# A change to a kernel

A Trainium2 kernel in raw Bass. Each change is traced through the code before it is run; then its result is given, and at the end why.

## The inputs

The reference program's inputs, by name, type and shape:

~~~text
L0_attn_x: float32 [2, 2048, 256]
L0_attn_W_qkv: float32 [256, 768]
L0_attn_W_out: float32 [256, 256]
L0_ffn_ln1_g: float32 [256]
L0_ffn_ln1_b: float32 [256]
L0_ffn_Wqkv: float32 [256, 768]
L0_ffn_Wproj: float32 [256, 256]
L0_ffn_ln2_g: float32 [256]
L0_ffn_ln2_b: float32 [256]
L0_ffn_Wgate: float32 [256, 8]
L0_ffn_W1: float32 [8, 256, 1024]
L0_ffn_b1: float32 [8, 1024]
L0_ffn_W2: float32 [8, 1024, 256]
L0_ffn_b2: float32 [8, 256]
L1_attn_Wq: float32 [256, 512]
L1_attn_Wk: float32 [256, 512]
L1_attn_Wv: float32 [256, 512]
L1_attn_Wo: float32 [512, 256]
L1_ffn_kernel: float32 [256, 256]
L1_ffn_bias: float32 [256]
L1_ffn_a: float32 [256, 16]
L1_ffn_b: float32 [16, 256]
~~~

## The kernel

This version passes the check below. Parts that the changes do not touch are left out, as marked.

~~~python
import concourse.bass as bass
from concourse import mybir
import itertools
from contextlib import ExitStack
F32 = mybir.dt.float32
F16 = mybir.dt.float16
BF16 = mybir.dt.bfloat16
U32 = mybir.dt.uint32
ALU = mybir.AluOpType
ACT = mybir.ActivationFunctionType
AX = mybir.AxisListType
P = 128
B, T, D, H = 2, 2048, 256, 16
GROUPS = 8
HG = 4
QB = 512
NQB = T // QB
NKC = T // P
MSHIFT = 2.0 ** 15
# ... lines 20 to 22 left out
MASK = -1.0e30
# ... lines 24 to 36 left out
    def sb(self, name, shape, dt):
        return self.stack.enter_context(self.nc.sbuf_tensor(f"{self.tag}_{name}", shape, dt))
    def ps(self, name, shape, dt=F32):
        return self.stack.enter_context(self.nc.psum_tensor(f"{self.tag}_{name}", shape, dt))
    def sem(self, name):
        if self.reuse:
            self.sems.append(self.nc.alloc_semaphore(name=f"{self.tag}_{name}"))
            return self.sems[-1]
        return self.stack.enter_context(self.nc.semaphore(f"{self.tag}_{name}"))
# ... lines 46 to 50 left out
    units = [(g, u) for g in range(GROUPS) for u in ((0, 1, 2, 3) if g == 0 else (3, 2, 1, 0) if g == GROUPS - 1 else (2, 0, 3, 1))]
    place = {unit: n for n, unit in enumerate(units)}
    ahead, late, count = [], None, {}
    for unit in units:
        g, u = unit
        n = 0
        for qt in range(4):
# ... lines 58 to 73 left out
    pairs = [(s, part) for s in steps for part in range(parts)]
# ... lines 75 to 80 left out
    exp_end, pv_end, row_at = [], [], {}
    at = n_item = n_pair = n_quad = of_unit = 0
# ... lines 83 to 92 left out
        unit, kc = pairs[n_pair][0]
# ... lines 94 to 176 left out
    for dst, src, r in ((qt, q_hi, 0), (kt, k_hi, 0), (qt, q_lo, 1), (kt, k_hi, 1), (qt, q_hi, 2), (kt, k_lo, 2)):
# ... lines 178 to 187 left out
        self.cleared, self.ready = c.sem("masks_cleared"), c.sem("masks_ready")
# ... lines 189 to 199 left out
def narrow_attention(nc, tag, C, q_hi, q_lo, k_hi, k_lo, v, out, q_first, k_first, first_ld, masks, A, heads, kv_sum, kvd):
    hd = 16
    st_slots, S_SLOTS = 2, 3
    K = 3 * hd
# ... lines 204 to 206 left out
    units, body, _ = narrow_schedule()
    place_of = {unit: n for n, unit in enumerate(units)}
    quads_done, done = {}, 0
    for ev in body:
# ... lines 211 to 215 left out
    QK_LOADS = 6 * heads_down * 16
    with Ctx(nc, tag, reuse=True) as c:
        QT = [q_first, c.sb("qT1", [P, across, T], F16)]
        KT = [k_first, c.sb("kT1", [P, across, T], F16)]
        V = [c.sb(f"v{k}", [P, NKC, HG * 32], F32) for k in range(2)]
        probs = c.sb("probs", [P, RING, HG, QB], F32)
        part = c.sb("part", [P, 2, 4 * HG, NQB], F32)
        rowmax = c.sb("rowmax", [P, 2, 4 * HG], F32)
        shift = c.sb("shift", [P, 2, 4 * HG, 2], F16)
        strip = c.sb("strip", [2 * HG, 2, QB], F16)
# ... lines 226 to 230 left out
        qk_ld = [c.sem(f"qk_ld{k}") for k in range(2)]
# ... lines 232 to 238 left out
        shift_ready = c.sem("shift_ready")
        strip_ready = c.sem("strip_ready")
        row_ready = [c.sem(f"row_ready{k}") for k in range(2)]
# ... lines 242 to 248 left out
        base = narrow_rows
# ... lines 250 to 374 left out
        def _(pe):
# ... lines 376 to 417 left out
            for ev in body:
# ... lines 419 to 447 left out
                elif ev[0] == "PV":
                    _, (g, u), kc = ev
                    off = max(0, kc - 4 * u) * P
                    last = kc == 4 * u + 3
# ... lines 452 to 465 left out
def summed_sets(u, last=False):
# ... lines 467 to 469 left out
class Slots:
    def __init__(self, units):
        self.set_of, self.role, self.slot, self.before, self.add_of = [], [], [], [], []
        self.first, self.last = [], []
        user, heads, others = {}, 0, 0
        for g, u in units:
            for size in summed_sets(u, (g, u) == units[-1]):
                self.first.append(len(self.slot))
                for role in range(size):
                    if role == 0:
                        slot, heads = heads % 3, heads + 1
                    else:
                        slot, others = 3 + others % 3, others + 1
                    quad = len(self.slot)
                    self.set_of.append(len(self.first) - 1)
                    self.role.append(role)
                    self.slot.append(slot)
                    self.before.append(user.get(slot))
# ... lines 488 to 500 stand in the diff
            for h in range(HG):
                for j in range(u + 1):
                    ahead.append(("S", unit, qt, h, j, QB if j < u else (qt + 1) * P))
# ... lines 504 to 513 left out
    last_of = {unit[0]: n for n, (unit, kc) in enumerate(steps)}
    COLUMN, SWITCH, BUSY = 0.417, 95, 1e15
    TURN = ((300.0, 600), (1300.0, 250), (2000.0, 600))
    pe = dve = act = pool = 0.0
# ... lines 518 to 524 stand in the diff
    made = 0.0
    body, due = [], []
    def turn_sums(until):
        nonlocal dve
        while due and due[0][0] <= until:
            when, unit, part = due.pop(0)
# ... lines 531 to 561 left out
        unit, kc = steps[n_pair // HG]
        first = ahead[at][1] if ahead[at][0] == "S" else ahead[at - 1][1]
        return place[first] + of_unit / count[first] - place[unit] - kc / (4 * unit[1] + 4)
    while at < len(ahead) or n_quad < len(steps) or len(sum_end) < len(slots.first):
# ... lines 566 to 651 left out
        else:
# ... lines 653 to 658 left out
            if steps[last_set][1] == 4 * s[0][1] + 3:
                due.extend((pe + wait, s[0], part) for part, (wait, _) in enumerate(TURN))
                free[1] = BUSY
    turn_sums(1e18)
    return units, body, (pe, dve, act, pool)
class Carried:
# ... lines 665 to 671 stand in the diff
                  for t in (self.q, self.k) for y in range(2)]
    def load_group(self, eng, C, qk, v, n):
# ... lines 674 to 680 stand in the diff
                              ).then_inc(self.group_ld, 16)
# ... lines 682 to 688 stand in the diff
                      ).then_inc(self.a_ld[k], 16)
    FINISH_PARTS = 1 + NQB
    def load_finish(self, eng, W, att, n):
        if n:
            self.load_value(eng, att, n - 1)
        else:
            eng.dma_start(self.w, W["Wo"].rearrange("(g p) n -> p g n", p=P)).then_inc(self.w_ld, 16)
def wide_attention(nc, tag, C, q_hi, q_lo, k_hi, k_lo, v, out, W, carried, turned, share, x_all, g_all, result):
# ... lines 697 to 699 left out
    ST_SLOTS, S_SLOTS = 3, 3
    K = 3 * hd
    units, body, _ = wide_schedule()
    items = sum(ev[0] in ("S", "T") for ev in body)
    place_of = {unit: n for n, unit in enumerate(units)}
    quads_done, sums_done, counts = {}, {}, [0, 0]
    for ev in body:
# ... lines 707 to 712 left out
    slots = Slots(units)
    last_unit = {g: [x for x in units if x[0] == g][-1] for g in range(GROUPS)}
    QK_LOADS = 6 * 16
    with Ctx(nc, tag) as c:
        QT = [carried.q, c.sb("qT1", [P, HG, T], F16)]
        KT = [carried.k, c.sb("kT1", [P, HG, T], F16)]
        V = [carried.v, c.sb("v1", [P, NKC, HG * 32], F32)]
        probs = c.sb("probs", [P, 6, HG, QB], F32)
        part = c.sb("part", [P, 2, 4 * HG, NQB], F32)
        rowmax = c.sb("rowmax", [P, 2, 4 * HG], F32)
        shift = c.sb("shift", [P, 2, 4 * HG, 2], F16)
        nothing = c.sb("nothing", [P, 4 * HG], F32)
        strip = c.sb("strip", [2 * HG, 2, QB], F16)
        later = c.sb("later", [P, QB], BF16)
# ... lines 727 to 732 left out
        qk_ld = [c.sem(f"qk_ld{k}") for k in range(2)]
        v_ld = [c.sem(f"v_ld{k}") for k in range(2)]
        const_ld = c.sem("const_ld")
        cleared = c.sem("cleared")
        later_ready = c.sem("later_ready")
# ... lines 738 to 742 left out
        shift_ready = c.sem("shift_ready")
        strip_ready = c.sem("strip_ready")
        row_ready = [c.sem(f"row_ready{k}") for k in range(2)]
# ... lines 746 to 758 left out
        def load(eng, g, n):
            k = g % 2
            if n < 6:
                r = n // 2
                dst, src = (QT, KT)[n % 2], (q_hi, k_hi, q_lo, k_hi, q_hi, k_lo)[n]
                eng.dma_start(dst[k][r * hd:(r + 1) * hd, :, :], src[g].rearrange("h d t -> d h t")).then_inc(qk_ld[k], 16)
            else:
                part = slice(NKC // 2 * (n - 6), NKC // 2 * (n - 5))
                eng.dma_start(V[k][:, part, :], v[g][:, part, :]).then_inc(v_ld[k], 16)
        LOADS, EVERY = 8, 4
        @block.sync
        def _(sp):
# ... lines 771 to 777 stand in the diff
                sp.wait_ge(scaled, t + 1)
                sp.dma_start(out[g, :, u * QB:(u + 1) * QB], otile[:, t % 2, :]).then_inc(out_stored[t % 2], 16)
                issued[t % 2] += 16
            for ev in body:
# ... lines 782 to 785 left out
                    if ended[0][1] == 5:
                        store(ended.pop(0)[0])
# ... lines 788 to 799 stand in the diff
                        loaded += 1
                    group, loaded = ev[1][0] + 2, 0
                    sp.wait_ge(pv_done, quads_done[ev[1]])
                    if group == GROUPS:
                        for k in range(2):
                            sp.wait_ge(out_stored[k], issued[k])
                elif ev[0] == "ST":
                    pairs += 1
                    if pairs % EVERY == 0 and group:
                        if loaded < (LOADS if group < GROUPS else Carried.FINISH_PARTS):
                            sp.wait_ge(st_ready, pairs)
# ... lines 811 to 818 left out
            for k in range(2):
                sp.wait_ge(out_stored[k], 16 * (len(units) // 2))
# ... lines 821 to 829 left out
        def _(pool):
            pool.memset(later[:, :], 0.0).then_inc(cleared, 1)
            pool.wait_ge(cleared, 1)
            pool.affine_select(out=later[:, QB - P:QB], in_=later[:, QB - P:QB], compare_op=ALU.is_ge, fill=MASK,
                               base=0, pattern=[[-1, P]], channel_multiplier=1).then_inc(later_ready, 1)
# ... lines 835 to 858 left out
        def _(act):
# ... lines 860 to 866 left out
            for ev in body:
# ... lines 868 to 875 left out
                if h == 0 and old is not None:
                    if slots.role[old] == 0:
                        act.wait_ge(sum_done, slots.set_of[old] + 1)
                    else:
                        act.wait_ge(add_done, slots.add_of[old])
                    act.wait_ge(pv_done, old + 1)
                act.wait_ge(st_ready, n + 1)
                act.activation(probs[:, slots.slot[quad], h, off:QB], st_ps[n % ST_SLOTS][:, off:QB],
                               ACT.Exp, scale=EXP_SCALE).then_inc(exp_done, 1)
# ... lines 885 to 887 left out
            while ended:
                evict(ended.pop(0))
# ... lines 890 to 895 stand in the diff
                if ev[0] == "S":
# ... lines 897 to 904 stand in the diff
                                                 accum_out=part[:, w % 2, qt * HG + h, j:j + 1]
                                                 ).then_inc(item_free, 1)
                    else:
                        dve.tensor_reduce(part[:, w % 2, qt * HG + h, j:j + 1],
                                          s_ps[n % S_SLOTS][:, 0:width], AX.X, ALU.max).then_inc(item_free, 1)
                    n += 1
                elif ev[0] == "M":
# ... lines 912 to 921 left out
                    dve.scalar_tensor_tensor(out=shift[:, b, :, 1], in0=rowmax[:, b, :],
                                             scalar=-1.0 / MSHIFT, in1=shift[:, b, :, 0],
                                             op0=ALU.mult, op1=ALU.subtract).then_inc(shift_ready, 1)
                    w += 1
# ... lines 926 to 936 stand in the diff
                    t = place_of[ev[1]]
                    if ev[2] == 0:
# ... lines 939 to 959 left out
        def _(pe):
            def score_tile(ev, n):
                _, (g, u), qt, h, j, width = ev
                q0 = u * QB + qt * P
                place = s_ps[n % S_SLOTS]
                if n >= S_SLOTS:
                    pe.wait_ge(item_free, n - S_SLOTS + 1)
                pe.matmul(place[:, 0:width], QT[g % 2][0:K, h, q0:q0 + P],
                          KT[g % 2][0:K, h, j * QB:j * QB + width], start=True, stop=True).then_inc(item_ready, 1)
            def key_tile(ev, n):
# ... lines 970 to 972 left out
                place = st_ps[n % ST_SLOTS]
                mm = pe.matmul(place[:, off:QB], KT[g % 2][0:K + 2, h, kc * P:(kc + 1) * P],
                               QT[g % 2][0:K + 2, h, u * QB + off:(u + 1) * QB],
                               start=True, stop=not diagonal)
                if diagonal:
                    mm = pe.matmul(place[:, off:off + P], C["ident16"][:, :], C["mask_kq"][:, :],
# ... lines 979 to 984 stand in the diff
            loaded, valued = {0}, {0}
            loads = lambda g: g // 2 + g % 2
            for ev in body:
                g = ev[1][0]
                if ev[0] == "S":
                    if g not in loaded:
                        loaded.add(g)
                        pe.wait_ge(qk_ld[g % 2], QK_LOADS * loads(g))
                    score_tile(ev, n)
                    n += 1
# ... lines 995 to 1001 stand in the diff
                                          shift[:, t % 2, qt * HG:(qt + 1) * HG, :]
                                          .rearrange("p h two -> p (h two)"),
                                          C["ident_f16"][:, :])
                    mm.then_inc(item_ready, 1)
                    n += 1
                elif ev[0] == "ST":
                    _, (g, u), kc, h = ev
# ... lines 1009 to 1015 stand in the diff
                    pairs += 1
                elif ev[0] == "PV":
                    _, (g, u), kc = ev
                    off = max(0, kc - 4 * u) * P
                    if kc == 0 and place_of[ev[1]]:
                        pe.wait_ge(out_ready, place_of[ev[1]])
# ... lines 1022 to 1031 left out
                elif ev[0] == "SM":
                    _, (g, u), kc = ev
                    if kc == 0 and place_of[ev[1]]:
                        pe.wait_ge(sum_turned, place_of[ev[1]])
                    off = max(0, kc - 4 * u) * P
                    pe.wait_ge(add_done, slots.add_of[slots.last[totals]])
# ... lines 1038 to 1045 left out
            for s, k, half in OUTPUTS:
# ... lines 1047 to 1049 left out
                place = s_ps[n % S_SLOTS]
# ... lines 1051 to 1058 left out
    C = {"ident16": c.sb("ident16", [P, P], BF16), "ident_f16": c.sb("ident_f16", [P, P], F16),
         "identf": c.sb("identf", [P, P], F32), "mask_qk": c.sb("mask_qk", [P, P], BF16),
         "mask_kq": c.sb("mask_kq", [P, P], BF16), "ones32": c.sb("ones32", [P, 32], F32), "onesf": c.sb("onesf", [P, P], F32),
         "ones16": c.sb("ones16", [P, P], BF16), "tri16": c.sb("tri16", [P, P], BF16),
         "shift_rows": shift_rows, "const_ready": c.sem("const_ready")}
# ... lines 1064 to 1071 left out
    pool.affine_select(out=C["tri16"][:, :], in_=C["tri16"][:, :], compare_op=ALU.is_ge,
                       fill=0.0, base=0, pattern=[[1, P]],
                       channel_multiplier=-1).then_inc(C["const_ready"], 1)
    for k in ("ident16", "ident_f16", "identf"):
        pool.affine_select(out=C[k][:, :], in_=C[k][:, :], compare_op=ALU.not_equal,
                           fill=1.0, base=0, pattern=[[-1, P]],
                           channel_multiplier=1).then_inc(C["const_ready"], 1)
    pool.affine_select(out=C["mask_qk"][:, :], in_=C["mask_qk"][:, :], compare_op=ALU.is_ge,
                       fill=MASK, base=0, pattern=[[-1, P]],
                       channel_multiplier=1).then_inc(C["const_ready"], 1)
    pool.affine_select(out=C["mask_kq"][:, :], in_=C["mask_kq"][:, :], compare_op=ALU.is_ge,
                       fill=MASK, base=0, pattern=[[1, P]],
                       channel_multiplier=-1).then_inc(C["const_ready"], 1)
    pool.wait_ge(C["const_ready"], 15)
NT = B * T // P
NB = B * T // QB
# ... lines 1088 to 1091 left out
        self.eng, self.sem, self.n = eng, sem, 0
    def link(self, ins):
        self.n += 1
        ins.then_inc(self.sem, 1)
        self.eng.wait_ge(self.sem, self.n)
# ... lines 1097 to 1103 left out
    link(dve.scalar_tensor_tensor(out=var, in0=diff, scalar=0.25, in1=var, op0=ALU.mult,
                                  op1=ALU.add))
# ... lines 1106 to 1113 left out
FF = 4 * D
NFF = FF // P
# ... lines 1116 to 1119 left out
        self.sem, self.names, self.done = sem, list(names), 0
        self.count = {n: k + 1 for k, n in enumerate(self.names)}
        assert len(self.count) == len(self.names)
    def step(self, name, ins):
        assert self.names[self.done] == name, (self.names[self.done], name)
        self.done += 1
        return ins.then_inc(self.sem, 1)
    def wait(self, eng, name):
        eng.wait_ge(self.sem, self.count[name])
class Banked:
    def __init__(self, c, tag, jobs, ring, shape=(P, 2, QB)):
        self.jobs, self.ring = jobs, ring
        self.index = {j[0]: n for n, j in enumerate(jobs)}
        self.tiles = [c.ps(f"{tag}{k}", list(shape)) for k in range(ring)]
    def tile(self, name):
        return self.tiles[self.index[name] % self.ring]
    def take(self, pe, name):
        n = self.index[name]
        if n >= self.ring:
            for marks, step in self.jobs[n - self.ring][1:]:
                marks.wait(pe, step)
        return self.tiles[n % self.ring]
# ... lines 1142 to 1145 left out
    pe_names = ["Txn 0", "Tz 0"]
    act_names = ["sqrt 0", "xnT 0", "hT 0", "turn 0", "turn 1", "sqrt 1", "square f", "square 0", "square 1",
                 "soft cos", "soft sin", "soft neg"]
    dve_names = [f"{s} 0" for s in ("stat", "moments", "root", "z", "xn")]
# ... lines 1150 to 1242 left out
        pe_s, act_s = Marks(c.sem("pe"), pe_names), Marks(c.sem("act"), act_names)
        dve_s, pool_s = Marks(c.sem("dve"), dve_names), Marks(c.sem("pool"), pool_names)
# ... lines 1245 to 1250 left out
        rot_jobs, jobs = [], []
# ... lines 1252 to 1271 left out
        rot, banks = Banked(c, "rot", rot_jobs, 1), Banked(c, "bank", jobs, 3)
# ... lines 1273 to 1720 left out
        rows, c, at = self.place(g)
# ... lines 1722 to 1744 left out
        rows, c, at = self.place(g)
# ... lines 1746 to 1753 left out
    PAIRS = NB // 2
# ... lines 1755 to 1763 left out
        last = GROUPS - 1
# ... lines 1765 to 1775 left out
            def tile(t):
                act.wait_ge(x_added, t + 1)
                act.activation(gated[:, t, :], x_ps[t % XS][:, D:WID], ACT.Copy).then_inc(x_copied, 1)
# ... lines 1779 to 1798 left out
            def tile(t):
                dve.wait_ge(x_ready, t + 1)
                tt(x_all[:, t, :], x_all[:, t, :], x_ps[t % XS][:, 0:D], ALU.add).then_inc(x_added, 1)
# ... lines 1802 to 1864 left out
def route(nc, C, W, logits, gather_at, gate, mix, den, kvd, w_out, z_rows, z_kept, rows_at, xin, rows_ld, load_next,
          x_all, shift, rstd, z, z_ready):
    WID = P + 8
    SLOTS = 2 * NT
    CHUNK = 16
    WIDE = E * NCT
    PAIRS = NT // 2
# ... lines 1872 to 1881 left out
        base = c.sb("base", [P, 2, NT], F32)
        keep = c.sb("keep", [P, 2, NT], F32)
        at = c.sb("at", [P, 2, NT], F32)
# ... lines 1885 to 1901 left out
        w_ld = c.sem("w_ld")
# ... lines 1903 to 2051 left out
    X = {"w1": [c.sb(f"w1{k}", [P, NF, FF], F32) for k in range(2)],
         "w2": [c.sb(f"w2{k}", [P, NFF, D], F32) for k in range(2)],
         "b1n": c.sb("b1n", [E * NFF, P], F32), "b2": c.sb("b2", [P, E, D], F32), "gb": c.sb("gb2", [P, NF, 2], F32),
         "ld": [c.sem(f"w_ld{k}") for k in range(2)], "bias_ld": c.sem("bias_ld")}
# ... lines 2056 to 2067 left out
def experts(nc, C, W, X, load_weights, z_rows, rows_at, xin, rows_ld, exp_out, mix, den):
    half = NFF // 2
# ... lines 2070 to 2072 left out
    jobs = turned(0, 0) + hidden(0, 0, range(half)) + turned(0, 1) + hidden(0, 0, range(half, NFF))
# ... lines 2074 to 2080 left out
    with Ctx(nc, "ex", reuse=True) as c:
# ... lines 2082 to 2085 left out
        b1n, b2, gb, w_ld = X["b1n"], X["b2"], X["gb"], X["bias_ld"]
# ... lines 2087 to 2090 left out
        pe_s = Marks(c.sem("pe"), [n for n, _ in jobs])
        act_s = Marks(c.sem("act"), [n for n, eng in jobs if eng == "act"])
        dve_s = Marks(c.sem("dve"), [n for n, eng in jobs if eng == "dve"])
# ... lines 2094 to 2169 left out
        def _(pe):
# ... lines 2171 to 2195 left out
            pe.wait_ge(w_ld, 64)
            pe.transpose(banks.tiles[7][:, 0:E * NFF], b1n[:, :], C["identf"][0:E * NFF, 0:E * NFF]).then_inc(b_t, 1)
            turn(0, 0)
            pe.wait_ge(X["ld"][0], 32)
# ... lines 2200 to 2203 left out
            for e in range(E):
                if e:
                    pe.wait_ge(X["ld"][e % 2], (e // 2 + 1) * 32)
# ... lines 2207 to 2212 left out
                    turn(e + 1, 1)
                second(e, 1)
# ... lines 2215 to 2221 stand in the diff
        if 0 < m <= PAIRS:
            pe_names.append(f"nT {m - 1}")
        if m == PAIRS + 1:
            pe_names.append("T 0")
# ... lines 2226 to 2242 stand in the diff
        act_names += [f"nT {m + 1}" if m + 1 < PAIRS else "T 0", f"s {m}"] + act_after.get(m, [])
    for b in range(NB):
        if 0 < b < NB - 2:
            act_names += [f"silu {b + 2}"]
        act_names += [f"hi {s} {b}" for s in ("qA", "qB")]
# ... lines 2248 to 2252 left out
        act_names += [f"hi kB {b}"]
        if b + 2 < NB:
            act_names += [f"sqrt {b + 2}"]
        act_names += [f"vA {b}", f"vB {b}"]
        if b + 1 < NB:
# ... lines 2258 to 2263 stand in the diff
        if b + 1 < NB:
            dve_names += [f"z {b + 1}"]
# ... lines 2266 to 2276 stand in the diff
        fg = c.sb("fg", [P, 2, 4, D], F32)
        stats = c.sb("stats", [P, NT, 6], F32)
# ... lines 2279 to 2283 left out
        xT = [c.sb(f"xT{k}", [P, NF, QB], F32) for k in range(2)]
        parts = c.sb("parts", [P, 2, 2, 4, QB], F16)
# ... lines 2286 to 2299 stand in the diff
        def _(sp):
            def load_x(b):
# ... lines 2302 to 2307 left out
            for n, name in enumerate(("Wq", "Wk", "Wv")):
                pe_s.wait(sp, f"s {2 * n + 5}")
                sp.dma_start(w[:, n], W[name].rearrange("(c p) n -> p c n", p=P)).then_inc(w_ld[0], 16)
# ... lines 2311 to 2313 left out
            sp.dma_start(bias[:, :], W["bias"].unsqueeze(0).to_broadcast([P, D])).then_inc(w_ld[1], 16)
            sp.wait_ge(w_kept, 16)
            sp.dma_start(w_ffn[:, :, :], w_saved).then_inc(w_ld[1], 16)
            for b in range(NB):
# ... lines 2318 to 2320 left out
                if b == NQB:
                    sp.wait_ge(part_out, 64 * NQB)
                    sp.wait_ge(v_kept, 64 * NQB)
                    group = 0
                for side, name in enumerate("qk"):
                    dve_s.wait(sp, f"lo {name}B {b}")
                    for lower in range(2):
                        dst = qk_out[side][lower].rearrange("(b g) h d t -> b g (h d) t", b=B)
                        sp.dma_start(dst[s, :, :, j * QB:(j + 1) * QB].rearrange("g p t -> p g t"),
                                     parts[:, side, lower, :, :]).then_inc(part_out, 16)
                    for _ in range(GROUP_AT.get((b, name), 0)):
                        carried.load_group(sp, C, qk_out, v_out, group)
                        group += 1
                act_s.wait(sp, f"vB {b}")
                for g in range(4):
                    sp.dma_start(v_out[s, g, :, 4 * j:4 * j + 4, :], vt[:, :, g * P:(g + 1) * P]).then_inc(v_kept, 16)
# ... lines 2337 to 2346 stand in the diff
                    dve_s.wait(pool, f"mixed {b - 2}")
                if 0 < b < 3:
                    pe_s.wait(pool, f"nT {5 + 2 * t if b == 1 else 12 + t}")
                elif b:
                    pe_s.wait(pool, f"{('qB', 'kB', 'vB', 'y')[t]} {b - 3}")
# ... lines 2352 to 2357 left out
        def _(act):
            step = act_s.step
            def linear(m):
                pe_s.wait(act, f"nT {m}")
                if m >= 2:
                    pe_s.wait(act, f"s {m - 2}")
                step(f"nT {m}", act.activation(nT[:, m % 2, :, :, :].rearrange("p t c n -> p (t c n)"),
                                               rot.tile(f"nT {m}")[:, 0, :], ACT.Copy))
# ... lines 2366 to 2380 left out
            def upper(side, name, half, b):
                job = f"{name}{half} {b}"
# ... lines 2383 to 2423 left out
                step(f"g {b}", act.activation(s_all[:, 4 * b:4 * b + 4, :], yt[:, :, :], ACT.Silu))
        @block.vector
# ... lines 2426 to 2431 stand in the diff
                    dve_s.wait(dve, f"x {b - 2}")
                dve.wait_ge(got[n % 8], 32 * (b // 2 + 1))
                link(stt(out=fg[:, b % 2, t, :], in0=rows[:, b % 2, t, 0, :], scalar=gate[:, 0, n:n + 1],
                         in1=x_all[:, n, :], op0=ALU.mult, op1=ALU.add))
                last = stt(out=fg[:, b % 2, t, :], in0=rows[:, b % 2, t, 1, :], scalar=gate[:, 1, n:n + 1],
# ... lines 2437 to 2451 left out
            def statistics(b):
                cols = slice(4 * b, 4 * b + 4)
                dve_s.wait(dve, f"x {b}")
                for t in range(4 * b, 4 * b + 4):
                    last = dve.bn_stats(stats[:, t, :], x_all[:, t, :])
# ... lines 2457 to 2459 left out
            def normalised(b):
# ... lines 2461 to 2465 left out
                for t in range(4):
                    n = 4 * b + t
                    last = dve.tensor_scalar(z[:, t, :], x_all[:, n, :], mean[:, n:n + 1], rstd[:, n:n + 1],
# ... lines 2469 to 2486 left out
            for b in range(NB):
# ... lines 2488 to 2491 left out
                    normalised(b + 1)
# ... lines 2493 to 2505 stand in the diff
                else:
# ... lines 2507 to 2512 stand in the diff
            def linear(m):
                d = rot.take(pe, f"nT {m}")
# ... lines 2515 to 2519 left out
            def project(m):
                d = banks.take(pe, f"s {m}")
                act_s.wait(pe, f"nT {m}")
                for y in range(2):
                    for f in range(NF):
# ... lines 2525 to 2530 stand in the diff
                for f in range(NF):
# ... lines 2532 to 2534 left out
            for m in range(PAIRS + 2):
# ... lines 2536 to 2541 left out
            for b in range(NB):
                act_s.wait(pe, f"T {b}")
                if b == 0:
                    pe.wait_ge(w_ld[0], 48)
                src = xT[b % 2]
                for side, s in enumerate("qk"):
                    for half in "AB":
                        d = banks.take(pe, f"{s}{half} {b}")
                        for y in range(2):
                            f = 2 * "AB".index(half) + y
                            for n in range(NF):
# ... lines 2553 to 2558 stand in the diff
                        t = 2 * "AB".index(half) + y
                        for n in range(NF):
# ... lines 2561 to 2568 stand in the diff
                for t in range(4):
                    for n in range(NF):
# ... lines 2571 to 2576 stand in the diff
    w_saved = dram("w_saved", [P, NF, D], F32)
    exp_out = dram("exp_out", [E * CAP, D], F32)
# ... lines 2579 to 2583 left out
    with Ctx(nc, "all") as c:
        C = constants(nc, c, W["shift_rows"])
# ... lines 2586 to 2594 left out
        with Ctx(nc, "lin") as lin:
# ... lines 2596 to 2599 left out
            mean, var, std, rstd, shift = (lin.sb(n, [P, NT], F32) for n in ("mean", "var", "std", "rstd", "shift"))
# ... lines 2601 to 2627 left out
        carried = Carried(c)
# ... lines 2629 to 2664 left out
def kernel(**inputs):
# ... lines 2666 to 2672 left out
    for name, a in given.items():
        arrays[f"in_{name}"] = a
        W[name] = nc.dram_tensor(f"in_{name}", a.shape, mybir.dt.from_np(a.dtype), kind="ExternalInput").ap()
# ... lines 2676 to 2679 left out
~~~

## The check

Each version is built for the chip and then run in the instruction-level simulator with its race detector on. The run must end, and the outputs must be finite and agree with the reference within bounds. A version can fail by a data race, a semaphore race, a deadlock, NaN or inf, wrong values, a read of memory that it has not written, or a refusal by the build. The simulator fills memory that was never written with NaN and refuses most reads of bytes that still belong to an earlier tile. The race detector takes semaphore waits and drains, with what follows from them, as order. Queue order serves between TensorE's matmuls and transposes, except in the row-tile case below; on another engine it does not order a compute instruction's write after an earlier compute instruction's read, whatever the distance. It also counts as data races, when nothing orders them, two engines on one PSUM bank and 32-partition quadrant, reads included; two matmuls from different row tiles of one tiling mode into one bank and quadrant; and two Pool instructions in which different Q7 cores both read or both write the same 16 partitions, the cores being counted from each operand's start partition. A wait on an engine's compute instruction covers its earlier compute instructions. Most reads of SBUF or PSUM bytes last written under another tensor's name are refused, padding included.

## Change 1, to the kernel above

~~~diff
--- before.py
+++ after.py
@@ -488,13 +488,29 @@
                     self.add_of.append(others)
                     user[slot] = quad
                 self.last.append(len(self.slot) - 1)
+EARLY = 2
+def early_jobs_of(u):
+    jobs = []
+    for qt in range(4):
+        for j in range(u + 1):
+            width = QB if j < u else (qt + 1) * P
+            together = 4 if width <= QB // 2 else 2
+            jobs += [(u, qt, h, together, j, width) for h in range(0, HG, together)]
+    return jobs
+EARLY_JOBS = [job for u in range(EARLY) for job in early_jobs_of(u)]
+EARLY_LAST = [max(i for i, job in enumerate(EARLY_JOBS) if job[0] == u) for u in range(EARLY)]
+EARLY_SLOTS = [(slot, b) for b, slots in ((4, "y"), (5, "qA qB kA kB vA y"), (6, "qA qB kA kB vA vB T y"), (7, "qA qB kA kB vA"))
+               for slot in slots.split()]
+EARLY_AT = {at: i for i, at in enumerate(EARLY_SLOTS)}
+EARLY_TURN = {("vB", 5): 0, ("vB", 7): 1}
+assert len(EARLY_SLOTS) == len(EARLY_JOBS)
 def wide_schedule():
     ST_SLOTS, S_SLOTS = 3, 3
     units = [(g, u) for g in range(GROUPS)
              for u in ((0, 1, 2, 3) if g == 0 else (3, 2, 1, 0) if g == GROUPS - 1 else (2, 0, 3, 1))]
     place = {unit: n for n, unit in enumerate(units)}
     ahead, late, count = [], None, {}
-    for unit in units:
+    for unit in units[EARLY:]:
         g, u = unit
         n = 0
         for qt in range(4):
@@ -518,7 +534,7 @@
     mode = 16
     slot_free, st_free = [0.0] * S_SLOTS, [0.0] * ST_SLOTS
     free, evictions = [0.0, 0.0], []
-    exp_end, pv_end, row_at, add_end, sum_end = [], [], {}, [], []
+    exp_end, pv_end, row_at, add_end, sum_end = [], [], {unit: 0.0 for unit in units[:EARLY]}, [], []
     slots = Slots(units)
     added = [q for q in range(len(steps)) if slots.role[q]]
     at = n_item = n_pair = n_quad = of_unit = 0
@@ -665,7 +681,8 @@
     def __init__(self, c):
         self.q, self.k = (c.sb(n, [P, HG, T], F16) for n in ("q", "k"))
         self.v = c.sb("v", [P, NKC, HG * 32], F32)
-        self.group_ld, self.w_ld = c.sem("group_ld"), c.sem("w_ld")
+        self.group_ld, self.w_ld, self.row_ld = c.sem("group_ld"), c.sem("w_ld"), c.sem("row_ld")
+        self.qk_ld = c.sem("qk_ld")
         self.a_ld = [c.sem(f"a_ld{k}") for k in range(NB // B)]
         self.w = self.v[:, 0:8, :].rearrange("p (g c) n -> p g (c n)", g=4)
         self.a = [t[:, 2 * y:2 * y + 2, :].bitcast(F32).rearrange("p a (b n) -> p (a b) n", n=QB)
@@ -674,7 +691,7 @@
         K = 32
         if n < 6:
             dst, src = (self.q, self.k)[n % 2], (qk[0][0], qk[1][0], qk[0][1], qk[1][0], qk[0][0], qk[1][1])[n]
-            eng.dma_start(dst[n // 2 * K:(n // 2 + 1) * K, :, :], src[0].rearrange("h d t -> d h t")).then_inc(self.group_ld, 16)
+            eng.dma_start(dst[n // 2 * K:(n // 2 + 1) * K, :, :], src[0].rearrange("h d t -> d h t")).then_inc(self.qk_ld, 16)
         elif n == 6:
             for h in range(HG):
                 eng.dma_start(self.k[3 * K:3 * K + 2, h, :], C["shift_rows"][2 * h:2 * h + 2, h, :]
@@ -682,7 +699,7 @@
         else:
             eng.dma_start(self.v[:, :, :], v[0, 0]).then_inc(self.group_ld, 16)
     GROUP_PARTS = 8
-    GROUP_LOADS = 11 * 16
+    QK_LOADS, GROUP_LOADS = 6 * 16, 5 * 16
     def load_value(self, eng, att, blk):
         k = blk % (NB // B)
         eng.dma_start(self.a[k], att.rearrange("(b g) r t -> b r g t", b=B)[blk // (NB // B), :, :, k * QB:(k + 1) * QB]
@@ -771,7 +788,7 @@
             for h in range(HG):
                 sp.dma_start(KT[1][K:K + 2, h, :], C["shift_rows"][2 * h:2 * h + 2, h, :]).then_inc(const_ld, 16)
             ended, issued = [], [0, 0]
-            pairs = group = loaded = 0
+            pairs, group, loaded = 0, 1, 0
             def store(unit):
                 g, u = unit
                 t = place_of[unit]
@@ -788,12 +805,10 @@
                 if ev[0] == "T":
                     g, u = ev[1]
                     w = place_of[ev[1]]
-                    sp.wait_ge(strip_ready, w + 1)
+                    sp.wait_ge(strip_ready, w - EARLY + 1)
                     for h in range(HG):
                         sp.dma_start(QT[g % 2][K:K + 2, h, u * QB:(u + 1) * QB],
                                      strip[2 * h:2 * h + 2, w % 2, :]).then_inc(row_ready[w % 2], 16)
-                    if w == 1:
-                        group, loaded = 1, 0
                 elif ev[0] == "EV" and ev[1] == last_unit[ev[1][0]] and ev[1][0] + 2 <= GROUPS:
                     while group < GROUPS and loaded < LOADS:
                         load(sp, group, loaded)
@@ -890,6 +905,7 @@
         @block.vector
         def _(dve):
             n, w = 0, 0
+            dve.wait_ge(later_ready, 1)
             dve.memset(nothing[:, :], 0.0).then_inc(nothing_ready, 1)
             dve.wait_ge(nothing_ready, 1)
             for ev in body:
@@ -897,8 +913,6 @@
                     _, (g, u), qt, h, j, width = ev
                     dve.wait_ge(item_ready, n + 1)
                     if j == u:
-                        if n == 0:
-                            dve.wait_ge(later_ready, 1)
                         dve.tensor_tensor_reduce(out=s_ps[n % S_SLOTS][:, 0:width], in0=s_ps[n % S_SLOTS][:, 0:width],
                                                  in1=later[:, QB - width:QB], scale=1.0, scalar=MASK,
                                                  op0=ALU.add, op1=ALU.max,
@@ -926,11 +940,11 @@
                 elif ev[0] == "T":
                     t = place_of[ev[1]]
                     dve.wait_ge(item_ready, n + 1)
-                    if t >= 2:
-                        dve.wait_ge(row_ready[t % 2], 16 * HG * (t // 2))
+                    if t >= EARLY + 2:
+                        dve.wait_ge(row_ready[t % 2], 16 * HG * (t // 2 - 1))
                     dve.tensor_copy(strip[:, t % 2, :], s_ps[n % S_SLOTS][0:2 * HG, 0:QB // 2].bitcast(F16)
                                     ).then_inc(strip_ready, 1)
-                    dve.wait_ge(strip_ready, t + 1)
+                    dve.wait_ge(strip_ready, t - EARLY + 1)
                     dve.nop().then_inc(item_free, 1)
                     n += 1
                 elif ev[0] == "N":
@@ -979,6 +993,7 @@
                                    start=False, stop=True)
                 mm.then_inc(st_ready, 1)
             pe.wait_ge(C["const_ready"], C["const_count"])
+            pe.wait_ge(carried.qk_ld, Carried.QK_LOADS)
             pe.wait_ge(carried.group_ld, Carried.GROUP_LOADS)
             steps_of = lambda u: 4 * u + 4
             n = pairs = quads = totals = 0
@@ -995,7 +1010,7 @@
                 elif ev[0] == "T":
                     t = place_of[ev[1]]
                     pe.wait_ge(item_free, n - S_SLOTS + 1)
-                    pe.wait_ge(shift_ready, t + 1)
+                    pe.wait_ge(shift_ready, t - EARLY + 1)
                     rows = s_ps[n % S_SLOTS][0:2 * HG, 0:QB // 2].bitcast(F16)
                     for qt in range(4):
                         mm = pe.transpose(rows[:, qt * P:(qt + 1) * P],
@@ -1009,7 +1024,10 @@
                     if kc == 0 and h == 0:
                         if g == 1:
                             pe.wait_ge(const_ld, HG * 16)
-                        pe.wait_ge(row_ready[place_of[ev[1]] % 2], 16 * HG * (place_of[ev[1]] // 2 + 1))
+                        if place_of[ev[1]] < EARLY:
+                            pe.wait_ge(carried.row_ld, 16 * HG * EARLY)
+                        else:
+                            pe.wait_ge(row_ready[place_of[ev[1]] % 2], 16 * HG * (place_of[ev[1]] // 2))
                     if pairs >= ST_SLOTS:
                         pe.wait_ge(exp_done, pairs - ST_SLOTS + 1)
                     key_tile(ev, pairs)
@@ -2215,7 +2233,7 @@
 def combine_and_project(nc, C, W, x, exp_out, gather_at, gate, x_all, mix, w_out, scale_qk, qk_out, v_out,
                         w_saved, w_kept, carried):
     PAIRS = NT // 2
-    GROUP_AT = {(4, "q"): 1, (4, "k"): 1, (4, "v"): 1, (5, "q"): 1, (5, "k"): 1, (5, "v"): 1, (6, "q"): 2}
+    GROUP_AT = {(4, "q"): 3, (4, "k"): 3, (4, "v"): 1, (5, "v"): 1}
     s_all = mix[:, :, :, :].rearrange("p t c n -> p t (c n)")
     pe_names, act_names, dve_names, jobs = [], [], [], []
     for m in range(PAIRS + 2):
@@ -2226,17 +2244,30 @@
         if m > 1:
             pe_names.append(f"s {m - 2}")
             jobs.append((f"s {m - 2}", "act", f"s {m - 2}"))
+    turns = [(f"nT {m}", "act", f"nT {m}") for m in range(PAIRS)] + [("T 0", "act", "T 0")]
+    def early_turns(at):
+        if at in EARLY_AT:
+            turns.append((f"S {EARLY_AT[at]}", "dve", f"max {EARLY_AT[at]}"))
+            pe_names.append(turns[-1][0])
+        if at in EARLY_TURN:
+            turns.append((f"row {EARLY_TURN[at]}", "dve", f"strip {EARLY_TURN[at]}"))
+            pe_names.append(turns[-1][0])
     for b in range(NB):
         for s in ("qA", "qB", "kA", "kB"):
             pe_names.append(f"{s} {b}")
             jobs.append((f"{s} {b}", "dve", f"lo {s} {b}"))
+            early_turns((s, b))
         for s in ("vA", "vB"):
             pe_names.append(f"{s} {b}")
             jobs.append((f"{s} {b}", "act", f"{s} {b}"))
+            early_turns((s, b))
         if b + 1 < NB:
             pe_names.append(f"T {b + 1}")
+            turns.append((f"T {b + 1}", "act", f"T {b + 1}"))
+            early_turns(("T", b))
         pe_names.append(f"y {b}")
         jobs.append((f"y {b}", "dve", f"y {b}"))
+        early_turns(("y", b))
     act_after = {6: ["silu 0"], 9: ["sqrt 0"], 15: ["silu 1"]}
     act_names += ["nT 0"]
     for m in range(PAIRS):
@@ -2258,6 +2289,16 @@
             act_names += [f"T {b + 1}"]
         act_names += [f"g {b}"]
     dve_names += ["mixed 0", "x 0", "moments 0", "z 0", "mixed 1", "x 1", "moments 1"]
+    def early_names(s, b):
+        names = []
+        if (s, b) in EARLY_AT:
+            i = EARLY_AT[s, b]
+            names += [f"max {i}"]
+            if i in EARLY_LAST:
+                names += [f"shift {EARLY_LAST.index(i)}"]
+        if (s, b) in EARLY_TURN:
+            names += [f"strip {EARLY_TURN[s, b]}"]
+        return names
     for b in range(NB):
         if b == 0:
             dve_names += ["lo qA 0", "lo qB 0"]
@@ -2266,11 +2307,14 @@
         if b + 2 < NB:
             dve_names += [f"mixed {b + 2}"]
         if b:
-            dve_names += [f"lo qA {b}", f"lo qB {b}"]
-        dve_names += [f"lo kA {b}"]
+            dve_names += early_names("qA", b) + [f"lo qA {b}"] + early_names("qB", b) + [f"lo qB {b}"]
+        dve_names += early_names("kA", b) + [f"lo kA {b}"]
         if b + 2 < NB:
             dve_names += [f"x {b + 2}", f"moments {b + 2}"]
-        dve_names += [f"lo kB {b}", f"y {b}"]
+        dve_names += early_names("kB", b) + [f"lo kB {b}"]
+        for s in ("vA", "vB", "T"):
+            dve_names += early_names(s, b)
+        dve_names += [f"y {b}"] + early_names("y", b)
     with Ctx(nc, "p2", reuse=True) as c:
         rows = c.sb("rows", [P, 2, 4, 2, D], F32)
         xs = [c.sb(f"xs{k}", [P, 4, D], F32) for k in range(2)]
@@ -2286,14 +2330,21 @@
         vt = c.sb("vt", [P, 4, 2 * D], F32)
         yt = c.sb("yt", [P, 4, D], F32)
         nT = carried.v[:, 0:8, :].rearrange("p (m t c) n -> p m t c n", m=2, t=2)
+        early_place = lambda d, y, together, width: (d[:, y, 0:width] if together == 2 else
+                                                     d[:, y // 2, y % 2 * width:(y % 2 + 1) * width])
+        part = c.sb("part", [P, EARLY, 4 * HG, NQB], F32)
+        rowmax = c.sb("rowmax", [P, EARLY, 4 * HG], F32)
+        shift = c.sb("shift", [P, EARLY, 4 * HG, 2], F16)
+        strip = c.sb("strip", [2 * HG, EARLY, QB], F16)
+        later = c.sb("later", [P, QB], BF16)
+        cleared, later_ready = c.sem("cleared"), c.sem("later_ready")
         got = [c.sem(f"got{k}") for k in range(8)]
         x_ld = [c.sem(f"x_ld{k}") for k in range(2)]
         w_ld = [c.sem(f"w_ld{k}") for k in range(2)]
         part_out, v_kept, ch = (c.sem(n) for n in ("part_out", "v_kept", "ch"))
         pe_s, act_s, dve_s = Marks(c.sem("pe"), pe_names), Marks(c.sem("act"), act_names), Marks(c.sem("dve"), dve_names)
         marks = {"act": act_s, "dve": dve_s}
-        turns = [(f"nT {m}", (act_s, f"nT {m}")) for m in range(PAIRS)] + [(f"T {b}", (act_s, f"T {b}")) for b in range(NB)]
-        rot = Banked(c, "rot", turns, 1)
+        rot = Banked(c, "rot", [(n, (marks[e], d)) for n, e, d in turns], 1)
         banks = Banked(c, "bank", [(n, (marks[e], d)) for n, e, d in jobs], 3)
         block = c.block()
         @block.sync
@@ -2337,10 +2388,21 @@
                 for _ in range(GROUP_AT.get((b, "v"), 0)):
                     carried.load_group(sp, C, qk_out, v_out, group)
                     group += 1
+                for u in range(EARLY):
+                    if b == NB - EARLY + u:
+                        dve_s.wait(sp, f"strip {u}")
+                        for h in range(HG):
+                            sp.dma_start(carried.q[96:98, h, u * QB:(u + 1) * QB], strip[2 * h:2 * h + 2, u, :]
+                                         ).then_inc(carried.row_ld, 16)
             sp.wait_ge(part_out, 64 * NB)
             sp.wait_ge(v_kept, 64 * NB)
+            sp.wait_ge(carried.row_ld, 16 * HG * EARLY)
         @block.gpsimd
         def _(pool):
+            pool.memset(later[:, :], 0.0).then_inc(cleared, 1)
+            pool.wait_ge(cleared, 1)
+            pool.affine_select(out=later[:, QB - P:QB], in_=later[:, QB - P:QB], compare_op=ALU.is_ge, fill=MASK,
+                               base=0, pattern=[[-1, P]], channel_multiplier=1).then_inc(later_ready, 1)
             for n in range(NT):
                 b, t = n // 4, n % 4
                 if b >= 2:
@@ -2426,6 +2488,38 @@
         def _(dve):
             step, tt, stt = dve_s.step, dve.tensor_tensor, dve.scalar_tensor_tensor
             link = Chain(dve, ch).link
+            def maxima(i):
+                u, qt, h, together, j, width = EARLY_JOBS[i]
+                pe_s.wait(dve, f"S {i}")
+                tile, row = rot.tile(f"S {i}"), qt * HG + h
+                if i == 0:
+                    dve.wait_ge(later_ready, 1)
+                if j < u:
+                    last = dve.tensor_reduce(part[:, u, row:row + 2, j:j + 1], tile[:, :, 0:width], AX.X, ALU.max)
+                else:
+                    for y in range(together):
+                        place = early_place(tile, y, together, width)
+                        last = dve.tensor_tensor_reduce(out=place, in0=place, in1=later[:, QB - width:QB], scale=1.0,
+                                                        scalar=MASK, op0=ALU.add, op1=ALU.max,
+                                                        accum_out=part[:, u, row + y, j:j + 1])
+                step(f"max {i}", last)
+            def shifts(u):
+                dve_s.wait(dve, f"max {EARLY_LAST[u]}")
+                link(dve.tensor_reduce(rowmax[:, u, :], part[:, u, :, 0:u + 1], AX.X, ALU.max))
+                link(dve.tensor_scalar(shift[:, u, :, 0], rowmax[:, u, :], -1.0 / MSHIFT, None, ALU.mult))
+                step(f"shift {u}", stt(out=shift[:, u, :, 1], in0=rowmax[:, u, :], scalar=-1.0 / MSHIFT,
+                                       in1=shift[:, u, :, 0], op0=ALU.mult, op1=ALU.subtract))
+            def early(s, b):
+                if (s, b) in EARLY_AT:
+                    i = EARLY_AT[s, b]
+                    maxima(i)
+                    if i in EARLY_LAST:
+                        shifts(EARLY_LAST.index(i))
+                if (s, b) in EARLY_TURN:
+                    u = EARLY_TURN[s, b]
+                    pe_s.wait(dve, f"row {u}")
+                    step(f"strip {u}", dve.tensor_copy(strip[:, u, :],
+                                                       rot.tile(f"row {u}")[0:2 * HG, 0, 0:QB // 2].bitcast(F16)))
             def mixed_tile(b, t):
                 n = 4 * b + t
                 if b >= 2 and t == 0:
@@ -2493,13 +2587,19 @@
                 if b + 2 < NB:
                     mixed(b + 2)
                 if b:
+                    early("qA", b)
                     lower(0, "q", "A", b)
+                    early("qB", b)
                     lower(0, "q", "B", b)
+                early("kA", b)
                 lower(1, "k", "A", b)
                 if b + 2 < NB:
                     combine(b + 2)
                     statistics(b + 2)
+                early("kB", b)
                 lower(1, "k", "B", b)
+                for s in ("vA", "vB", "T"):
+                    early(s, b)
                 pe_s.wait(dve, f"y {b}")
                 if b:
                     act_s.wait(dve, f"g {b - 1}")
@@ -2507,6 +2607,7 @@
                     dve.wait_ge(w_ld[1], 32)
                 step(f"y {b}", tt(yt[:, :, :], banks.tile(f"y {b}")[:, :, :].rearrange("p m (t d) -> p (m t) d", t=2),
                                   bias[:, :].unsqueeze(1).to_broadcast([P, 4, D]), ALU.add))
+                early("y", b)
         @block.tensor
         def _(pe):
             step = pe_s.step
@@ -2525,6 +2626,26 @@
                         mm = pe.matmul(d[:, 0, y * D:(y + 1) * D], nT[:, m % 2, y, f, :], w_out[:, f, :],
                                        start=f == 0, stop=f == NF - 1)
                 step(f"s {m}", mm)
+            def early(s, b):
+                if (s, b) in EARLY_AT:
+                    i = EARLY_AT[s, b]
+                    u, qt, h, together, j, width = EARLY_JOBS[i]
+                    d = rot.take(pe, f"S {i}")
+                    if i == 0:
+                        pe.wait_ge(carried.qk_ld, Carried.QK_LOADS)
+                    for y in range(together):
+                        mm = pe.matmul(early_place(d, y, together, width),
+                                       carried.q[0:96, h + y, u * QB + qt * P:u * QB + (qt + 1) * P],
+                                       carried.k[0:96, h + y, j * QB:j * QB + width], start=True, stop=True)
+                    step(f"S {i}", mm)
+                if (s, b) in EARLY_TURN:
+                    u = EARLY_TURN[s, b]
+                    dve_s.wait(pe, f"shift {u}")
+                    d = rot.take(pe, f"row {u}")[0:2 * HG, 0, 0:QB // 2].bitcast(F16)
+                    for qt in range(4):
+                        mm = pe.transpose(d[:, qt * P:(qt + 1) * P], shift[:, u, qt * HG:(qt + 1) * HG, :]
+                                          .rearrange("p h two -> p (h two)"), C["ident_f16"][:, :])
+                    step(f"row {u}", mm)
             def turn(b):
                 dve_s.wait(pe, f"z {b}")
                 d = rot.take(pe, f"T {b}")
@@ -2553,6 +2674,7 @@
                                 mm = pe.matmul(d[:, y, :], w[:, side, n, f * P:(f + 1) * P], src[:, n, :],
                                                start=n == 0, stop=n == NF - 1)
                         step(f"{s}{half} {b}", mm)
+                        early(f"{s}{half}", b)
                 for half in "AB":
                     d = banks.take(pe, f"v{half} {b}")
                     for y in range(2):
@@ -2561,8 +2683,10 @@
                             mm = pe.matmul(d[:, y, :], src[:, n, t * P:(t + 1) * P], w[:, 2, n, :],
                                            start=n == 0, stop=n == NF - 1)
                     step(f"v{half} {b}", mm)
+                    early(f"v{half}", b)
                 if b + 1 < NB:
                     turn(b + 1)
+                    early("T", b)
                 d = banks.take(pe, f"y {b}")
                 if b == 0:
                     pe.wait_ge(w_ld[1], 32)
@@ -2571,6 +2695,7 @@
                         mm = pe.matmul(d[:, t // 2, (t % 2) * D:(t % 2 + 1) * D], src[:, n, t * P:(t + 1) * P],
                                        w_ffn[:, n, :], start=n == 0, stop=n == NF - 1)
                 step(f"y {b}", mm)
+                early("y", b)
 def build(nc, W, x, out):
     dram = lambda name, shape, dt: nc.dram_tensor(name, shape, dt, kind="Internal").ap()
     z_rows = dram("z_rows", [NT * P, D], F32)
~~~

### Trace

1. The hunks, in order.
- Job tables: `EARLY = 2`, `EARLY_JOBS`, `EARLY_LAST`, `EARLY_SLOTS`, `EARLY_AT`, `EARLY_TURN`; `ahead` starts at `units[EARLY:]`, and `row_at` is preset.
- `Carried`: new `row_ld` and `qk_ld`; the six q/k loads count on `qk_ld`; `GROUP_LOADS` becomes 80.
- Wide sync: `group` starts at 1, strip waits are lowered by `EARLY`, and the `w == 1` switch is gone.
- Wide vector: the `later_ready` wait moves to the front; `T` thresholds are shifted.
- Wide tensor: a `qk_ld` wait, a shifted `shift_ready`, and `row_ld` for places 0 and 1.
- `combine_and_project`: `GROUP_AT`, the name lists, the `turns` order, new tensors `part`, `rowmax`, `shift`, `strip`, `later`, two semaphores, and new Pool, vector, tensor and sync work.

2. Does the job count match the slots? For u=0, j=0, the widths are 128, 256, 384, 512, giving 1+1+2+2 = 6 jobs. For u=1, j=0 gives two jobs in each of four qt, 8, and j=1 gives 6 more. The total is 20. The slots are 1+6+8+5 = 20, so the assertion holds. `EARLY_LAST` is [5, 19]. Job 5 sits at (vA,5) and job 19 at (vA,7); the turns come at (vB,5) and (vB,7), just behind each.

3. Do the `Marks` orders agree with the issued code? At b=6 PE issues qA 6, S 7, qB 6, S 8, kA 6, S 9, kB 6, S 10, vA 6, S 11, vB 6, S 12, T 7, S 13, y 6, S 14. `early_turns` appends exactly these, with `T {b + 1}` before `early_turns(("T", b))`. Vector issues max 7, lo qA, max 8, lo qB, max 9, lo kA, max 10, lo kB, max 11, 12, 13, y 6, max 14. `early_names` gives the same, with `shift 0` after max 5 and `strip 0` next. `s 0` and `S 0` differ by case. No assertion fires.

4. Can the single rot tile close a cycle? First use: S 0 takes after `T 5`, which ACT consumes without needing S 0.
At b=5, S 1 waits max 0, which vector issues after y 4. kB 5 needs lo qA 5, which precedes max 2. vA 5 needs lo qB 5, S 5 needs max 4. Vector reaches max 4 after x 7 and moments 7; neither needs vA 5. ACT's sqrt 7 follows hi kB 5, and vA 5 on ACT follows it. Then row 0 waits shift 0, T 6 waits strip 0, and y 5 waits lo kB 5: all precede vector's own wait for y 5. S 6 waits ACT's T 6, which follows vB 5.
At b=6, T 7 waits max 12 and S 13 waits ACT's T 7, whose producer is already issued. At b=7, S 19 waits max 18, row 1 waits shift 1 and max 19, and y 7 follows. Each wait points backwards, so the order is acyclic in the printed lines. Pool's b=7 gather waits for names of block 4 and mixed 5, also earlier.

5. Could S 0 wait on loads that never come? `GROUP_AT` gives parts 0,1,2 at (4,q), 3,4,5 at (4,k), 6 at (4,v), 7 at (5,v). Sync first passes `part_out` 256 and `v_kept` 256, so group 0's DRAM data is complete. `qk_ld` reaches 6×16 = 96, `QK_LOADS`. These loads need only lo qB 4 and lo kB 4, both before y 4 on vector. `group_ld` gets 4×16+16 = 80. The full value is awaited; the Trainium skill's DMA page ("DMA: Bandwidth & Descriptors") says only the full count means that the data landed.

6. Does the V load destroy `nT`, which lives in `carried.v`? Part 7 is issued at b=5, after lo kB 5 and vB 5. PE has finished every `s m` before that, since the PAIRS loop precedes the block loop. That ordering separates them.

7. Do the score tiles hold valid places? `rot` is [P, 2, 512] fp32, two banks; three `bank` tiles use the other six. With `together == 2`, head y fills bank y; with 4, offsets are y%2·width inside bank y//2, at most 512 columns. Two starts share a bank, and the second clears bits only, as the skill page "PSUM — Partial Sum Buffer" states; the first sum is already complete with `stop=True`. No later matmul adds to it.

8. Is each vector read written and legal? For j<u, `together` is always 2 and width 512, so `tile[:, :, 0:width]` is fully written. Its result [P,2,1] matches `row:row + 2, j:j + 1`. The diagonal form takes one PSUM input and one SBUF input, both at partition 0. `part` gets all 16 rows: for u=1, columns 0 and 1; for u=0, column 0, and `0:u + 1` reads just those. `later` is written by Pool in this context, with `cleared` between memset and select, and awaited at i=0.

9. Is same-engine vector order covered? `shifts` begins with a wait on `max EARLY_LAST[u]`, which covers earlier maxima. Two `link` calls separate rowmax, the high half and the low half. PE waits `shift u` before transposing. The output [8,512] fp16 fits 256 fp32 words; the vector copy waits `row u`; T 6 waits `strip 0` before overwriting the tile.

10. Who writes q rows 96:98? Sync at b=6 waits `strip 0`, at b=7 `strip 1`, and issues four DMAs each: 8×16 = 128 on `row_ld`, awaited at the end of the context and again by PE. Score matmuls read rows 0:96 only. Strip u is written once, so its source is never overwritten in flight.

11. Wide thresholds. The first in-phase unit is (0,2), place 2, with vector's w = 0: both have parity 0. PE waits `shift_ready` 1, sync waits `strip_ready` 1. Place 2 needs `row_ready[0]` 64·1; place 3 needs `row_ready[1]` 64. Reuse at t=4 waits 64·(2−1) = 64, the first trip. Place 31: PE waits 64·15; the odd places 3..31 are 15 units, so the count exists. Strip parity, shift parity and counts agree. The `M` lines that guard `shift` reuse are left out; those printed count by w.

12. Does `group = 1` from the start race? Its destinations QT[1], KT[1], V[1] are fresh, and the sources were finished by `part_out` 64·NB and `v_kept` 64·NB. Sync's `st_ready` waits follow body order, which PE shares, and early units need only `row_ld`. The switch to group 2 still waits `pv_done`, and `while group < GROUPS and loaded < LOADS` still finishes the leftovers. The moved `later_ready` wait still precedes every diagonal reduction.

13. Space: part 512, rowmax 128, shift 128, strip 2048, later 1024 bytes, 3840 per partition. The total cannot be formed from the printed lines. PSUM does not grow.

14. Weighing: no fault followed from the printed lines. The riskiest new access is the interleaved use of the one `rot` tile by scores, strips and T turns; `rot.take`, fed by the reordered `turns`, closes it. Remaining doubt lies in unprinted `M` and scheduler lines and in space. The forecast is a pass.

Verdict before the run: it passes the check (chance of passing: 83 in 100).

### Result

The version passed the check.

## Why change 1 passed

A near version failed with a semaphore race:

~~~text
SemaphoreRace: PE (I-20264) waits for semaphore $151 all_group_ld >= 96, which can be met by SP (I-18580) (incremented it to 16), SP (I-18581) (incremented it to 32), SP (I-18582) (incremented it to 48), SP (I-18586) (incremented it to 64), SP (I-18587) (incremented it to 80), SP (I-18588) (incremented it to 96) and also by SP (I-18587) (incremented it to 80), SP (I-18588) (incremented it to 96), SP (I-18594) (incremented it to 112), SP (I-18595) (incremented it to 128), SP (I-18596) (incremented it to 144), SP (I-18597) (incremented it to 160): on hardware the wait may pass after either.
~~~

From that version to this one:

~~~diff
--- before.py
+++ after.py
@@ -683,4 +683,5 @@
         self.v = c.sb("v", [P, NKC, HG * 32], F32)
         self.group_ld, self.w_ld, self.row_ld = c.sem("group_ld"), c.sem("w_ld"), c.sem("row_ld")
+        self.qk_ld = c.sem("qk_ld")
         self.a_ld = [c.sem(f"a_ld{k}") for k in range(NB // B)]
         self.w = self.v[:, 0:8, :].rearrange("p (g c) n -> p g (c n)", g=4)
@@ -691,5 +692,5 @@
         if n < 6:
             dst, src = (self.q, self.k)[n % 2], (qk[0][0], qk[1][0], qk[0][1], qk[1][0], qk[0][0], qk[1][1])[n]
-            eng.dma_start(dst[n // 2 * K:(n // 2 + 1) * K, :, :], src[0].rearrange("h d t -> d h t")).then_inc(self.group_ld, 16)
+            eng.dma_start(dst[n // 2 * K:(n // 2 + 1) * K, :, :], src[0].rearrange("h d t -> d h t")).then_inc(self.qk_ld, 16)
         elif n == 6:
             for h in range(HG):
@@ -699,5 +700,5 @@
             eng.dma_start(self.v[:, :, :], v[0, 0]).then_inc(self.group_ld, 16)
     GROUP_PARTS = 8
-    GROUP_LOADS = 11 * 16
+    QK_LOADS, GROUP_LOADS = 6 * 16, 5 * 16
     def load_value(self, eng, att, blk):
         k = blk % (NB // B)
@@ -993,4 +994,5 @@
                 mm.then_inc(st_ready, 1)
             pe.wait_ge(C["const_ready"], C["const_count"])
+            pe.wait_ge(carried.qk_ld, Carried.QK_LOADS)
             pe.wait_ge(carried.group_ld, Carried.GROUP_LOADS)
             steps_of = lambda u: 4 * u + 4
@@ -2631,5 +2633,5 @@
                     d = rot.take(pe, f"S {i}")
                     if i == 0:
-                        pe.wait_ge(carried.group_ld, 6 * 16)
+                        pe.wait_ge(carried.qk_ld, Carried.QK_LOADS)
                     for y in range(together):
                         mm = pe.matmul(early_place(d, y, together, width),
~~~

The place that could most easily have broken is the first score matmul of the early work. At `i == 0` PE reads `carried.q[0:96, ...]` and `carried.k[0:96, ...]` in the middle of the load stream. Parts 0 to 5 bring those rows. Part 6 (four shift-row DMAs) is issued at `(4, "v")`, and nothing makes sync hold it back until that wait has passed or until parts 0 to 5 have landed.

In the near version all of them counted on `group_ld`, and PE waited for `6 * 16`. The message lists two sets of six increments that reach 96: the six that come first, or I-18587 and I-18588 plus I-18594 to I-18597. By order and count the last four are likely the shift rows, and I-18580 to I-18582 and I-18586 are q/k parts. The second set would leave those four loads unfinished.

Here parts 0 to 5 increment `qk_ld`, and both PE waits on it ask for `QK_LOADS` = 96, everything that semaphore ever gets. The shift rows and V stay on `group_ld`, 64 + 16 = 80, also awaited in full. The message states the deciding rule: different increments must not be able to meet one wait. The DMA page gives the chip's reason: DMAs finish independently, and one in flight can fill another's count. The kernel before the change used one semaphore, but waited for its whole total, 11 × 16 = 176.

The trace in hindsight. The forecast was right. Step 5 decided it: it counted `qk_ld` to 6×16 = 96 and `group_ld` to 4×16+16 = 80 and noted that the full value is awaited. It did not ask what a partial wait on a shared semaphore would allow, which is the fault of the near version, and step 14 ranked the `rot` tile as the riskiest access instead. The pass settles, for this checker, the two doubts left open: space, whose total step 13 could not form, and the unprinted scheduler and `M` lines on which step 11 partly rested. It settles nothing about the chip.

To carry over. When a change adds an earlier wait for part of a group of DMAs, check whether other DMAs on the same semaphore are ordered neither after that wait nor after the increments that it counts. If any are, the part needs such an order or its own semaphore, awaited at the full count, or the wait must count those other DMAs in full too.
